# A change to a kernel

A Trainium2 kernel in raw Bass. Each change is traced through the code before it is run; then its result is given, and at the end why.

## The inputs

From the reference program:

~~~python
kernel_name = 'mk_perceiver_d1_seqx_r4_c825d0'
~~~

The reference program's inputs, by name, type and shape:

~~~text
x: float32 [32, 32, 1024]
ctx_4096: float32 [32, 257, 1024]
L0_xattn_Wq: float32 [1024, 1024]
L0_xattn_Wk: float32 [1024, 256]
L0_xattn_Wv: float32 [1024, 256]
L0_xattn_Wo: float32 [1024, 1024]
L0_attn_eta: float32 [1]
L0_ffn_gate_w: float32 [1024, 8]
L0_ffn_expert_w: float32 [8, 1024, 1024]
~~~

## The kernel

This version passes the check below. Parts that the changes do not touch are left out, as marked.

~~~python
from contextlib import ExitStack
import concourse.bass as bass
from concourse import mybir
ALU = mybir.AluOpType
ACT = mybir.ActivationFunctionType
AXX = mybir.AxisListType.X
F32 = mybir.dt.float32
F32R = mybir.dt.float32r
U32 = mybir.dt.uint32
I32 = mybir.dt.int32
P = 128
B = 32
SQ = 32
SK = 257
D = 1024
KC = D // P
# ... lines 17 to 19 left out
NT = B * SQ // P
# ... lines 21 to 23 left out
E = 8
SKP = SK + 1
PASSES = ((0, 0), (0, 1), (1, 0))
SLOT = KC * D
SLOT_BYTES = 4 * SLOT
HIGH0, HIGH1, LOW0, LOW1, STAGE = (i * SLOT_BYTES for i in range(5))
class Shared:
    def __init__(self, nc, ctx):
        sb = lambda *a: ctx.enter_context(nc.sbuf_tensor(*a))
        sem = lambda n: ctx.enter_context(nc.semaphore(n))
        self.ident = sb("ident", [P, P], F32)
        base = nc.sbuf_base
        sb("shared_map", [P, 4 * SLOT + 4 * D], F32)
        self.at = lambda name, offset, shape, dtype=F32: nc.alloc_sbuf_tensor_at(name, shape, dtype, offset=base + offset)
        self.wkv = [self.at("wkv_" + part, HIGH1 + i * SLOT_BYTES // 2, [P, KC, 2 * KV], F32R) for i, part in enumerate("hl")]
        self.cx = self.at("cx", STAGE, [P, 2, 2, D])
        self.oT = self.at("oT", HIGH0, [P, KC, B * SQ])
# ... lines 41 to 46 stand in the diff
        self.cl_loaded, self.cx_loaded = sem("cl_loaded"), [sem("cx_loaded0"), sem("cx_loaded1")]
        self.w_h_ready, self.w_l_ready = sem("w_h_ready"), sem("w_l_ready")
        self.idx = sb("idx", [P, 2, 2], I32)
        self.xg = self.at("xg", STAGE, [P, 2, D])
        self.idx_loaded, self.xg_loaded = sem("idx_loaded"), sem("xg_loaded")
def pipelined(eng, n, step, head=1, tail=1):
    assert head % 2 == 1
    pairs = (n - head - tail) // 2
    for t in range(head):
        step(t, t % 2)
    with eng.Fori(0, pairs) as i:
        step(2 * i + head, head % 2)
        step(2 * i + head + 1, (head + 1) % 2)
    for t in range(head + 2 * pairs, n):
        step(t, t % 2)
def wait_apart(eng, sem, value, passed):
    eng.wait_ge(sem, value)
    if not known(value):
        eng.sem_inc(passed, 1)
def known(t):
    return isinstance(t, int)
class Norm:
# ... lines 69 to 79 left out
    def on_vector(self, dve, t, out, src):
# ... lines 81 to 85 left out
        return dve.tensor_scalar(out, src, self.mean_var[:, 0:1], self.rstd[:, 0:1], ALU.subtract, ALU.mult)
# ... lines 87 to 94 left out
WKV_SPLIT = {NT - 3: range(KC // 2), NT - 2: range(KC // 2, KC)}
def queries(nc, sh, x, wq, wk, wv, context, q_dram, cl):
    with ExitStack() as ctx:
        sb = lambda *a: ctx.enter_context(nc.sbuf_tensor(*a))
        sem = lambda n: ctx.enter_context(nc.semaphore(n))
        ident, banks, wkv, cx, chunk_loaded, cx_loaded = sh.ident, sh.banks, sh.wkv, sh.cx, sh.chunk_loaded, sh.cx_loaded
        q_stored = sh.q_stored
        wkv_raw = sh.at("wkv_raw", STAGE, [P, KC, 2 * KV])
        wq_raw = sh.at("wq_raw", HIGH0, [P, KC, D])
        wq_s = [sh.at("wq_h", LOW0, [P, KC, D], F32R), sh.at("wq_l", LOW1, [P, KC, D], F32R)]
        x_in = sb("x_in", [P, 2, D], F32)
        xn = sb("xn", [P, 2, D], F32)
        xT = [sb("xT_h", [P, 2, D], F32R), sb("xT_l", [P, 2, D], F32R)]
        q_sb = sb("q_sb", [P, 2, D], F32)
        qT = [sb("qT_h", [P, 2, D], F32R), sb("qT_l", [P, 2, D], F32R)]
# ... lines 110 to 124 left out
        def _(sp):
# ... lines 126 to 128 left out
            for c in range(KC):
                sp.dma_start(wq_raw[:, c, :], wq[c * P:(c + 1) * P, :]).then_inc(chunk_loaded[c], 16)
# ... lines 131 to 134 left out
            def step(t, par):
                if not known(t) or t + 2 < NT:
                    sp.wait_ge(xn_ready, t + 1)
                    load_x(t + 2, par)
            pipelined(sp, NT, step, tail=3)
            sp.dma_start(cl[:, :], context[:, 2 * P, :]).then_inc(sh.cl_loaded, 16)
# ... lines 141 to 144 left out
        def _(pool):
# ... lines 146 to 150 left out
            pipelined(pool, NT, lambda t, par: norm.on_gpsimd(pool, t))
        @block.scalar
        def _(act):
            def xT_high(t, par):
                if not known(t) or t >= 2:
                    act.wait_ge(q_done, 2 * t - 2)
                for h in range(2):
                    act.wait_ge(xT_done, 2 * t + h + 1)
                    act.activation(xT[0][:, par, h * 512:(h + 1) * 512], xT_ps[h][:, :], ACT.Copy).then_inc(xT_h_ready, 1)
            xT_high(0, 0)
            for c in range(KC):
                act.wait_ge(chunk_loaded[c], 16)
                act.activation(wq_s[0][:, c, :], wq_raw[:, c, :], ACT.Copy).then_inc(wq_h_ready, 1)
            def step(t, par):
                if not known(t) or t + 1 < NT:
                    xT_high(t + 1, 1 - par)
                if known(t) and t in WKV_SPLIT:
                    for n in range(2):
                        act.wait_ge(wkv_loaded[n], 16)
                    for c in WKV_SPLIT[t]:
                        act.activation(wkv[0][:, c, :], wkv_raw[:, c, :], ACT.Copy).then_inc(wkv_h_ready, 1)
                for h in range(2):
# ... lines 173 to 175 left out
                    act.activation(q_sb[:, par, h * 512:(h + 1) * 512], q_ps[par][h][:, :], ACT.Copy).then_inc(q_copied, 1)
# ... lines 177 to 180 left out
            def store_q(t, par):
                act.wait_ge(qT_l_ready, t + 1)
                for part in range(2):
                    act.dma_start(q_dram[part, bass.ds(t, 1)].rearrange("a p n -> p (a n)"),
                                  qT[part][:, par, :].bitcast(F32)).then_inc(q_stored[par], 16)
            def qT_high(t, par):
                if not known(t) or t >= 2:
                    act.wait_ge(q_stored[par], (t - par) * 16)
                for h in range(2):
                    act.wait_ge(qT_done, 2 * t + h + 1)
                    o = act.activation(by_batch(qT[0][:, par, :])[:, 4 * h:4 * h + 4],
                                       qT_ps[h][:, :].rearrange("p (m b q) -> p m b q", m=4, q=SQ), ACT.Copy, scale=SCALE)
                    if h == 1:
                        o.then_inc(qT_h_ready, 1)
            pipelined(act, NT, step, head=3, tail=3)
# ... lines 196 to 199 left out
        def _(dve):
# ... lines 201 to 205 left out
            def xT_low(t, par):
                for h in range(2):
                    dve.wait_ge(xT_h_ready, 2 * t + h + 1)
                    dve.tensor_tensor(xT[1][:, par, h * 512:(h + 1) * 512], xT_ps[h][:, :],
                                      xT[0][:, par, h * 512:(h + 1) * 512].bitcast(F32), ALU.subtract).then_inc(xT_l_ready, 1)
            def qT_low(t, par):
# ... lines 212 to 214 left out
                for h in range(2):
                    for m in range(4):
                        o = dve.scalar_tensor_tensor(out=by_batch(qT[1][:, par, :])[:, 4 * h + m],
                                                     in0=qT_ps[h][:, m * P:(m + 1) * P].rearrange("p (b q) -> p b q", q=SQ),
                                                     scalar=SCALE, in1=by_batch(qT[0][:, par, :])[:, 4 * h + m].bitcast(F32),
                                                     op0=ALU.mult, op1=ALU.subtract)
# ... lines 221 to 224 left out
            for c in range(KC):
                dve.wait_ge(wq_h_ready, c + 1)
                dve.tensor_tensor(wq_s[1][:, c, :], wq_raw[:, c, :], wq_s[0][:, c, :].bitcast(F32), ALU.subtract).then_inc(wq_ready, 1)
            def step(t, par):
                if not known(t) or t + 1 < NT:
                    xT_low(t + 1, 1 - par)
                if not known(t) or t + 2 < NT:
                    normalize(t + 2, par)
                if known(t) and t in WKV_SPLIT:
                    for c in WKV_SPLIT[t]:
                        dve.wait_ge(wkv_h_ready, c + 1)
                        dve.tensor_tensor(wkv[1][:, c, :], wkv_raw[:, c, :], wkv[0][:, c, :].bitcast(F32),
                                          ALU.subtract).then_inc(wkv_l_ready, 1)
                if not known(t) or t >= 1:
                    qT_low(t - 1, 1 - par)
            pipelined(dve, NT, step, head=3, tail=3)
            qT_low(7, 1)
        @block.tensor
        def _(pe):
# ... lines 244 to 261 left out
            def step(t, par):
# ... lines 263 to 265 left out
                for k in range(KC):
                    if known(t) and t == 0:
                        pe.wait_ge(wq_ready, k + 1)
                    if k == 4 and (not known(t) or t + 1 < NT):
# ... lines 270 to 279 left out
            pipelined(pe, NT, step, head=3)
# ... lines 281 to 283 left out
def context_rows(context, b):
    return context[bass.ds(b, 1), 0:2 * P, :].rearrange("o (p a) n -> p (o a n)", a=2)
def slot_head(s):
    return s // 4, s % 4
def cat_index(s):
    j, g = slot_head(s)
    return 2 * g + j
def slot_cols(s):
    j, g = slot_head(s)
    return slice((4 * j + g) * DH, (4 * j + g + 1) * DH)
def over_batches(eng, step):
    pipelined(eng, B + 2, step, head=3, tail=5)
class Stages:
    def __init__(self, b):
        self.project = not known(b) or b < B
        self.next = not known(b) or b + 1 < B
        self.heads = not known(b) or 1 <= b <= B
        self.rest = not known(b) or b >= 2
# ... lines 302 to 309 stand in the diff
    with ExitStack() as ctx:
        sb = lambda *a: ctx.enter_context(nc.sbuf_tensor(*a))
        sem = lambda n: ctx.enter_context(nc.semaphore(n))
        ident, banks, wkv, cx, oT, wo_s, chunk_loaded, cx_loaded = (
            sh.ident, sh.banks, sh.wkv, sh.cx, sh.oT, sh.wo, sh.chunk_loaded, sh.cx_loaded)
        half = SLOT_BYTES // 2
        cT = [sh.at("cT_" + part, LOW0 + i * half, [P, 2, KC, 2 * P], F32R) for i, part in enumerate("hl")]
        kT = [sh.at("kT_" + part, LOW1 + i * half, [P, 2, 2, SKP], F32R) for i, part in enumerate("hl")]
        clT = [sh.at("clT_" + part, LOW1 + i * half + 16 * SKP, [P, KC, P], F32R) for i, part in enumerate("hl")]
        zeros = sh.at("zeros", LOW1 + 16 * SKP + 4 * KC * P, [P, 512])
        vl_sb = sh.at("vl_sb", LOW1 + half + 16 * SKP + 4 * KC * P, [B, KV])
        kl = [sh.at("kl_" + part, LOW1 + i * half + 16 * SKP + 4 * KC * P + 4 * 512, [P, 2, B], F32R) for i, part in enumerate("hl")]
        assert 16 * SKP + 4 * KC * P + 4 * 512 + 8 * B <= half
        wo_raw = [sh.at("wo_raw0", STAGE, [P, KC // 2, D]), sh.at("wo_raw1", LOW0, [P, KC // 2, D])]
        wo_loaded = lambda c: wo_raw[c // (KC // 2)][:, c % (KC // 2), :]
        kcat = sb("kcat", [P, 2, 4 * 2, SKP], F32R)
        qcat = sb("qcat", [P, 2, NG, REP * SQ], F32R)
        v_sb = sb("v_sb", [P, 2, 2, KV], F32)
# ... lines 328 to 360 left out
        def queries_stored(eng):
            for par in range(2):
                eng.wait_ge(sh.q_stored[par], 32 * NT // 2)
        block = ctx.enter_context(nc.Block())
        @block.sync
        def _(sp):
# ... lines 367 to 372 left out
            def step(b, par):
# ... lines 374 to 385 left out
                for part, ready in enumerate((kT_h_ready, kT_l_ready)):
                    if part == 0:
                        wait_apart(sp, klast_ready, 2 * b + 2, passed)
                    sp.wait_ge(ready, b + 1)
                    sp.dma_start(k_dram[part, par], kT[part][:, par, :, :].rearrange("p j n -> p (j n)").bitcast(F32)).then_inc(k_stored[part], 16)
                for part in range(2):
                    sp.wait_ge(k_stored[part], 16 * b + 16)
                    for c in (part, part + 2):
                        sp.dma_start(kcat[c * DH:(c + 1) * DH, par, :, :].rearrange("d (g j) n -> d g (j n)", g=4).bitcast(F32),
                                     k_dram[part, par].rearrange("(g d) n -> d g n", g=4)).then_inc(kcat_loaded[par], 16)
# ... lines 396 to 399 left out
            def load_wo(c):
                sp.dma_start(wo_loaded(c), wo[c * P:(c + 1) * P, :]).then_inc(chunk_loaded[c], 16)
            over_batches(sp, step)
        @block.gpsimd
        def _(pool):
            pool.memset(zeros[:, :], 0.0).then_inc(zeros_ready, 1)
            for part in range(2):
                pool.memset(clT[part][:, :, :].bitcast(F32), 0.0).then_inc(pads_ready, 1)
                pool.memset(kT[part][:, :, :, SK:SKP].bitcast(F32), 0.0).then_inc(pads_ready, 1)
# ... lines 409 to 411 left out
            def q_of_batch(b, part):
                return q_dram[part, bass.ds(b // BT, 1), :, bass.ds((b % BT) * NG * SQ, NG * SQ)].rearrange("o (g d) n -> d (o g) n", g=4)
            def step(b, par):
                st = Stages(b)
                if st.project:
# ... lines 417 to 419 left out
                    for part in range(2):
                        pool.tensor_copy(kT[part][:, par, :, SK - 1:SK], kl[part][:, :, bass.ds(b, 1)].bitcast(F32)).then_inc(klast_ready, 1)
# ... lines 422 to 434 left out
        def _(act):
            def context_high(b, par, m):
# ... lines 437 to 439 left out
                act.activation(cT[0][:, par, 2 * m:2 * m + 2, :].rearrange("p a n -> p (a n)"), cT_ps[m % 2][:, :], ACT.Copy).then_inc(cT_h_ready, 1)
            def copy_v(b, par):
# ... lines 442 to 444 left out
                act.activation(v_sb[:, par, :, :].rearrange("p a n -> p (a n)"), v_ps[:, :], ACT.Copy).then_inc(v_copied, 1)
            def split_wo(c):
                act.wait_ge(v_done, B)
                act.wait_ge(chunk_loaded[c], 32)
                act.activation(wo_s[0][:, c, :], wo_loaded(c), ACT.Copy).then_inc(wo_h_ready, 1)
            act.wait_ge(pads_ready, 4)
            act.wait_ge(clT_done, 1)
            act.activation(clT[0][:, :, 0:B], cT_ps[0][:, 0:KC * B].rearrange("p (k b) -> p k b", b=B), ACT.Copy).then_inc(clT_h_ready, 1)
            act.wait_ge(kvl_done, 2)
            act.activation(kl[0][:, :, :].rearrange("p j b -> p (j b)"), k_ps[:, 0:2 * B], ACT.Copy).then_inc(kl_h_ready, 1)
            act.activation(vl_sb[:, :], v_ps[0:B, 0:KV], ACT.Copy).then_inc(vl_copied, 1)
# ... lines 456 to 458 left out
            def step(b, par):
                st = Stages(b)
                for s in range(NG):
# ... lines 462 to 465 left out
                    if s == 3 and st.project:
# ... lines 467 to 469 left out
                        act.activation(kT[0][:, par, :, 0:2 * P], k_ps[:, :].rearrange("p (j n) -> p j n", j=2), ACT.Copy).then_inc(kT_h_ready, 1)
# ... lines 471 to 473 left out
                    if s == 1 and st.rest:
                        act.wait_ge(last_turned, b - 1)
                        act.activation(plT[:, :], v_ps[0:NG, 0:P], ACT.Copy).then_inc(last_copied, 1)
                    if s == 4 and st.rest:
                        act.wait_ge(o_done, b - 1)
                        act.activation(oT[:, :, bass.ds((b - 2) * SQ, SQ)],
                                       o_ps[:, 0:2 * P].rearrange("p (m q) -> p m q", q=SQ), ACT.Copy).then_inc(o_copied, 1)
# ... lines 481 to 488 left out
        def _(dve):
            def context_low(b, par, m):
                dve.wait_ge(cT_h_ready, 4 * b + m + 1)
                high = cT[0][:, par, 2 * m:2 * m + 2, :].rearrange("p a n -> p (a n)").bitcast(F32)
                dve.tensor_tensor(cT[1][:, par, 2 * m:2 * m + 2, :].rearrange("p a n -> p (a n)"), cT_ps[m % 2][:, :],
                                  high, ALU.subtract).then_inc(cT_l_ready, 1)
            dve.wait_ge(clT_h_ready, 1)
            dve.tensor_tensor(clT[1][:, :, 0:B], cT_ps[0][:, 0:KC * B].rearrange("p (k b) -> p k b", b=B),
                              clT[0][:, :, 0:B].bitcast(F32), ALU.subtract).then_inc(clT_l_ready, 1)
            dve.wait_ge(kl_h_ready, 1)
            dve.tensor_tensor(kl[1][:, :, :].rearrange("p j b -> p (j b)"), k_ps[:, 0:2 * B],
                              kl[0][:, :, :].rearrange("p j b -> p (j b)").bitcast(F32), ALU.subtract).then_inc(kl_l_ready, 1)
# ... lines 501 to 503 left out
            def normalize(a, ap, i):
# ... lines 505 to 507 left out
                dve.tensor_scalar(prob[:, ap, i, 0:SK], prob[:, ap, i, 0:SK], rsums[:, i:i + 1], None, ALU.mult).then_inc(prob_ready, 1)
            def step(b, par):
                st = Stages(b)
                for s in range(NG):
# ... lines 512 to 521 left out
                    if s == 3 and st.project:
# ... lines 523 to 525 left out
                        dve.tensor_tensor(kT[1][:, par, :, 0:2 * P], k_ps[:, :].rearrange("p (j n) -> p j n", j=2),
                                          kT[0][:, par, :, 0:2 * P].bitcast(F32), ALU.subtract).then_inc(kT_l_ready, 1)
                    if s % 2 == 1 and st.next:
                        context_low(b + 1, 1 - par, s // 2)
                    for c in wo_chunks(b, s):
                        if c == 0:
                            for part in range(2):
                                dve.wait_ge(k_stored[part], 16 * B)
                        dve.wait_ge(wo_h_ready, c + 1)
                        dve.tensor_tensor(wo_s[1][:, c, :], wo_loaded(c), wo_s[0][:, c, :].bitcast(F32), ALU.subtract).then_inc(wo_l_ready, 1)
            over_batches(dve, step)
        @block.tensor
        def _(pe):
# ... lines 539 to 593 left out
            pe.wait_ge(sh.cl_loaded, 16)
# ... lines 595 to 644 left out
                    if s == 7 and st.next:
                        pe.wait_ge(cT_l_ready, 4 * b + 6)
                        pe.wait_ge(kT_l_ready, b + 1)
                    project(b, par, s, True)
                    if s >= 2 and st.heads:
                        turn_prob(b - 1, 1 - par, s - 2)
                    if s % 2 == 0 and st.next:
                        transpose_context(b + 1, 1 - par, s // 2)
                    if s == 0 and st.project:
                        pe.wait_ge(cT_l_ready, 4 * b + 4)
                    project(b, par, s, False)
                    if s == 6 and st.heads:
                        times_values(b - 1, 1 - par, 0)
                    if s == 2 and st.rest:
                        times_values(b - 2, par, 1)
            over_batches(pe, step)
MT = 2 * NT + E - 1
# ... lines 662 to 675 stand in the diff
        yT = sb("yT", [P, D], F32)
        x3 = sb("x3", [P, 2, D], F32)
        n = sb("n", [P, 2, D], F32)
        x3z = n
        nT = sb("nT", [P, D], F32)
        gate_sb = sb("gate_sb", [P, KC, E], F32)
        eta_sb = sb("eta_sb", [P, 1], F32)
        low = sb("low", [P, 1], F32)
        prob = sb("prob2", [P, SQ], F32)
        psum_row = sb("psum_row", [P, 1], F32)
        scale = sb("scale", [P, 2, 1], F32)
        probT = sb("probT", [P, P], F32)
        logits = sb("logits", [P, E], F32)
        top = sb("top", [P, E], F32)
        top_i = sb("top_i", [P, E], U32)
        gap = sb("gap", [P, 1], F32)
        egap = sb("egap", [P, 1], F32)
# ... lines 693 to 695 left out
        before = sb("before", [P, E], F32)
        ranked = sb("ranked", [P, E], F32)
        row = sb("row", [P, 2, E], F32)
        slot = sb("slot", [P, 2 * NT], I32)
# ... lines 700 to 703 left out
        entries = sb("entries", [P, 4 * NT], I32)
        no_tokens = sb("no_tokens", [P, 2 * ROWS // P], I32)
        counts = sb("counts", [P, E], F32)
        steps128 = sb("steps128", [P, E, NT], F32)
        over = sb("over", [P, E, NT], F32)
# ... lines 709 to 716 left out
        e_f = sb("e_f", [1, 2, COLS], F32)
        f_f = sb("f_f", [1, 2, COLS], F32)
# ... lines 719 to 721 left out
        o_ps, t_ps, r_ps, g_ps, e_ps = banks[0:2], banks[2:4], banks[4:6], banks[6], banks[7]
        x_loaded = [sem("x2_loaded0"), sem("x2_loaded1")]
        small_loaded, slots_cleared = sem("small_loaded"), sem("slots_cleared")
        consts = sem("consts")
        ot_h_ready, ot_l_ready, xo_done, x2_ready, y_ready = sem("ot_h_ready"), sem("ot_l_ready"), sem("xo_done"), sem("x2_ready"), sem("y_ready")
        t_done, t_copied, g_done, low_ready, prob_ready, probT_ready = (
            sem("t_done"), sem("t_copied"), sem("g_done"), sem("low_ready"), sem("prob_ready"), sem("probT_ready"))
        psr_ready, scale_ready, r_done, z_ready, x3_ready, n_ready = (
            sem("psr_ready"), sem("scale_ready"), sem("r_done"), sem("z_ready"), sem("x3_ready"), sem("n_ready"))
        x3_stored = [sem("x3_stored0"), sem("x3_stored1")]
        gate_done, logits_ready, route, gap_ready, egap_ready, both_ready, rank_done, rows_ready = (
            sem("gate_done"), sem("logits_ready"), sem("route"), sem("gap_ready"), sem("egap_ready"), sem("both_ready"),
            sem("rank_done"), sem("rows_ready"))
        scattered, counted, plan, passed = sem("scattered"), sem("counted"), sem("plan"), sem("passed2")
        N_STEPS = NT + 3
        def steps(eng, step):
            pipelined(eng, N_STEPS, step, head=3, tail=4)
# ... lines 739 to 744 stand in the diff
            return 2 * t - 3
        @block.sync
        def _(sp):
            def load_x(t, par):
                sp.dma_start(x_in[:, par, :], x[bass.ts(t, P), :]).then_inc(x_loaded[par], 16)
            load_x(0, 0)
            load_x(1, 1)
            sp.dma_start(gate_sb[:, :, :], gate.rearrange("(c p) e -> p c e", p=P)).then_inc(small_loaded, 16)
            sp.dma_start(eta_sb[:, :], eta.rearrange("(a b) -> a b", a=1).to_broadcast([P, 1])).then_inc(small_loaded, 16)
            sp.wait_ge(consts, 10)
            sp.dma_start(slot_dram.rearrange("(p n) o -> p (n o)", p=P), no_tokens[:, :]).then_inc(slots_cleared, 16)
            def step(t, par):
# ... lines 757 to 765 stand in the diff
                    sp.dma_start(out[bass.ds((t - 2) * P, P), :], x3[:, par, :]).then_inc(x3_stored[par], 16)
            steps(sp, step)
            for par in range(2):
                sp.wait_ge(x3_stored[par], 32 * NT // 2)
        @block.gpsimd
        def _(pool):
            pool.memset(probT[:, :], 0.0).then_inc(consts, 1)
            pool.memset(ones[:, :], 1.0).then_inc(consts, 1)
            pool.memset(before[:, :], 0.0).then_inc(consts, 1)
            pool.iota(no_tokens[:, :], [[1, 2 * ROWS // P]], base=B * SQ, channel_multiplier=2 * ROWS // P).then_inc(consts, 1)
            pool.memset(zero8[:, :], 0.0).then_inc(consts, 1)
            pool.iota(expert_iota[:, :], [[1, E]], base=0, channel_multiplier=0, allow_small_or_imprecise_dtypes=True).then_inc(consts, 1)
            pool.iota(region[:, :], [[B * SQ, E]], base=0, channel_multiplier=0, allow_small_or_imprecise_dtypes=True).then_inc(consts, 1)
            pool.iota(entries[:, :].rearrange("p (t k c) -> p t k c", k=2, c=2)[:, :, :, 0], [[P, NT], [0, 2]], base=0,
                      channel_multiplier=1).then_inc(consts, 1)
            pool.iota(steps128[:, :, :], [[0, E], [P, NT]], base=0, channel_multiplier=0, allow_small_or_imprecise_dtypes=True).then_inc(consts, 1)
            pool.iota(tile_iota[:, :], [[1, COLS]], base=0, channel_multiplier=0, allow_small_or_imprecise_dtypes=True).then_inc(consts, 1)
            pool.wait_ge(consts, 10)
            pool.affine_select(out=earlier[:, :], in_=ones[:, :], compare_op=ALU.is_gt, fill=0.0, base=0,
# ... lines 785 to 804 left out
            def slot_of(t, c):
                return slot[:, bass.ds(2 * t + c, 1)]
# ... lines 807 to 810 left out
            pool.wait_ge(scattered, 16 * 2 * NT)
            pool.dma_start(sh.idx[:, 0, :], slot_dram[0:P, :]).then_inc(sh.idx_loaded, 16)
            pool.wait_ge(x2_ready, 2 * NT)
            for par in range(2):
                pool.wait_ge(x3_stored[par], 32 * NT // 2)
            pool.wait_ge(sh.idx_loaded, 16)
            pool.indirect_dma_start(sh.xg[:, 0, :], None, n_dram, bass.IndirectOffsetOnAxis(ap=sh.idx[:, 0, 0:1], axis=0),
                                    bounds_check=B * SQ - 1, oob_is_err=False).then_inc(sh.xg_loaded, 16)
        @block.scalar
        def _(act):
            def ot_high(t, par):
                if not known(t) or t >= 2:
                    act.wait_ge(xo_done, 2 * t - 2)
                act.activation(ot[0][:, par, :, :], oT[:, :, bass.ds(t * P, P)], ACT.Copy).then_inc(ot_h_ready, 1)
            ot_high(0, 0)
            def copy_turned(dst, number):
                for h in range(2):
                    act.wait_ge(t_done, 2 * number + h + 1)
                    act.activation(dst[:, h * 512:(h + 1) * 512], t_ps[h][:, :], ACT.Copy).then_inc(t_copied, 1)
            def step(t, par):
                if on(t, -1) and on(t, 0):
                    ot_high(t + 1, 1 - par)
                if on(t, 1):
                    if not known(t) or t >= 2:
                        act.wait_ge(g_done, t - 1)
                    copy_turned(yT, turned_before(t))
                if on(t, 2):
                    if not known(t) or t >= 3:
                        act.wait_ge(gate_done, t - 2)
                    copy_turned(nT, turned_before(t) + (1 if on(t, 1) else 0))
                if on(t, 3):
                    act.wait_ge(gap_ready, t - 2)
                    act.activation(egap[:, :], gap[:, :], ACT.Exp).then_inc(egap_ready, 1)
                if on(t, 1):
# ... lines 845 to 854 stand in the diff
            def ot_low(t, par):
                dve.wait_ge(ot_h_ready, t + 1)
                dve.tensor_tensor(ot[1][:, par, :, :], oT[:, :, bass.ds(t * P, P)], ot[0][:, par, :, :].bitcast(F32), ALU.subtract).then_inc(ot_l_ready, 1)
            ot_low(0, 0)
            dve.wait_ge(consts, 11)
            dve.wait_ge(small_loaded, 32)
            def step(t, par):
                if on(t, 1):
                    dve.wait_ge(x_loaded[1 - par], (t - 2 + par) * 8 + 16)
                    if not known(t) or t >= 3:
                        dve.wait_ge(x3_ready, 2 * (t - 3) + 2)
                    for h in range(2):
                        dve.wait_ge(xo_done, 2 * (t - 1) + h + 1)
                        dve.tensor_tensor(x2[:, 1 - par, h * 512:(h + 1) * 512], o_ps[h][:, :], x_in[:, 1 - par, h * 512:(h + 1) * 512], ALU.add).then_inc(x2_ready, 1)
                    dve.wait_ge(x2_ready, 2 * t)
                    norm2.on_vector(dve, t - 1, y[:, 1 - par, :], x2[:, 1 - par, :]).then_inc(y_ready, 1)
                if on(t, 2):
                    if not known(t) or t >= 4:
                        dve.wait_ge(x3_stored[par], (t - 2 - par) * 16)
                    wait_apart(dve, scale_ready, t - 1, passed)
                    for h in range(2):
                        dve.wait_ge(r_done, 2 * (t - 2) + h + 1)
                        dve.scalar_tensor_tensor(out=x3z[:, par, h * 512:(h + 1) * 512], in0=r_ps[h][:, :], scalar=scale[:, par, :],
                                                 in1=y[:, par, h * 512:(h + 1) * 512], op0=ALU.mult, op1=ALU.add).then_inc(z_ready, 1)
                if on(t, 3):
                    route_tile(t - 3)
                if on(t, 2):
                    dve.wait_ge(x3_ready, 2 * (t - 2) + 2)
# ... lines 883 to 891 stand in the diff
                    dve.wait_ge(g_done, t)
                    dve.tensor_reduce(low[:, :], g_ps[:, 0:SQ], AXX, ALU.min).then_inc(low_ready, 1)
                    dve.wait_ge(prob_ready, t)
                    dve.reciprocal(scale[:, 1 - par, :], psum_row[:, :]).then_inc(psr_ready, 1)
                    if not known(t) or t >= 2:
                        dve.wait_ge(r_done, 2 * (t - 1))
                    for b in range(BT):
                        q = slice(b * SQ, (b + 1) * SQ)
                        o = dve.transpose(probT[q, q], prob[q, :])
                    o.then_inc(probT_ready, 1)
                    dve.wait_ge(psr_ready, t)
                    dve.tensor_scalar(scale[:, 1 - par, :], scale[:, 1 - par, :], eta_sb[:, 0:1], None, ALU.mult).then_inc(scale_ready, 1)
            def chain(o, count):
                o.then_inc(route, 1)
                wait_apart(dve, route, count, passed)
            def route_tile(t):
                c = 12 * t
                dve.wait_ge(gate_done, t + 1)
                chain(dve.tensor_copy(logits[:, :], e_ps[:, 0:E]), c + 1)
                chain(dve.max(top[:, :], logits[:, :]), c + 2)
                dve.tensor_tensor(gap[:, :], top[:, 1:2], top[:, 0:1], ALU.subtract).then_inc(gap_ready, 1)
# ... lines 913 to 917 left out
            def rank_tile(t):
# ... lines 919 to 923 left out
                dve.tensor_tensor(weight[1], egap[:, :], weight[0], ALU.mult)
# ... lines 925 to 927 left out
                chain(dve.tensor_tensor(row[:, :, :], hot[:, :, :], ranked[:, :].unsqueeze(1).to_broadcast([P, 2, E]), ALU.mult), c + 10)
                chain(dve.tensor_reduce(slot_f[:, :], row[:, :, :], AXX, ALU.add), c + 11)
                chain(dve.tensor_copy(slot[:, bass.ds(2 * t, 2)], slot_f[:, :]), c + 12)
# ... lines 931 to 933 left out
            def then(o):
                pc[0] += 1
                o.then_inc(plan, 1)
                dve.wait_ge(plan, pc[0])
            dve.wait_ge(counted, 1)
            then(dve.tensor_copy(counts[:, :], e_ps[:, 0:E]))
            then(dve.tensor_tensor(over[:, :, :], counts[:, :].unsqueeze(2).to_broadcast([P, E, NT]), steps128[:, :, :], ALU.is_gt))
            then(dve.tensor_reduce(n_tiles[:, :], over[:, :, :], AXX, ALU.add))
            then(dve.tensor_scalar(n_tiles1[:, :], n_tiles[:, :], 1.0, None, ALU.max))
            then(dve.tensor_tensor_scan(first[:, :], n_tiles1[:, :], zero8[:, :], 0.0, ALU.add, ALU.add))
            then(dve.tensor_tensor(f_f[:, 0, :], tile_iota[:, :], first[0:1, E - 1:E].to_broadcast([1, COLS]), ALU.is_lt))
            then(dve.tensor_copy(tiles[:, 3, :], f_f[:, 0, :]))
            then(dve.tensor_copy(tiles[:, 4, :], first[0:1, E - 1:E].to_broadcast([1, COLS])))
            then(dve.tensor_tensor(first[:, :], first[:, :], n_tiles1[:, :], ALU.subtract))
            first_b = first[0:1, :].unsqueeze(1).to_broadcast([1, COLS, E])
            then(dve.tensor_tensor(reached[:, :, :], tile_iota[:, :].unsqueeze(2).to_broadcast([1, COLS, E]), first_b, ALU.is_ge))
            then(dve.tensor_tensor(start[:, :, :], reached[:, :, :], first_b, ALU.mult))
            then(dve.tensor_reduce(e_f[:, 0, :], reached[:, :, :], AXX, ALU.add))
            then(dve.tensor_reduce(e_f[:, 1, :], start[:, :, :], AXX, ALU.max))
            then(dve.tensor_scalar(f_f[:, 0, :], e_f[:, 0, :], -1.0, None, ALU.add))
            then(dve.tensor_tensor(f_f[:, 1, :], tile_iota[:, :], e_f[:, 1, :], ALU.subtract))
            then(dve.tensor_copy(tiles[:, 0, :], f_f[:, 0, :]))
            then(dve.tensor_copy(tiles[:, 1, :], f_f[:, 1, :]))
            then(dve.memset(only[:, :], 0.0))
# ... lines 958 to 963 stand in the diff
            then(dve.tensor_scalar(e_f[:, 0, :], f_f[:, 1, :], 1.0, None, ALU.is_equal))
            then(dve.tensor_tensor(e_f[:, 0, :], e_f[:, 0, :], e_f[:, 1, :], ALU.mult))
            then(dve.tensor_copy(tiles[:, 5, :], e_f[:, 0, :]))
            then(dve.tensor_copy(tiles[:, 6, :], only[:, :]))
        @block.tensor
        def _(pe):
            def product(t, par, unit):
                h = unit // 4
                if unit == 0:
                    pe.wait_ge(ot_l_ready, t + 1)
                if unit % 4 == 0 and (not known(t) or t >= 1):
                    pe.wait_ge(x2_ready, 2 * (t - 1) + h + 1)
                for k in range(unit % 4 * 2, unit % 4 * 2 + 2):
                    for m, (a, b) in enumerate(PASSES):
                        o = pe.matmul(o_ps[h][:, :], ot[a][:, par, k, :], wo_s[b][:, k, h * 512:(h + 1) * 512],
                                      start=(k == 0 and m == 0), stop=(k == KC - 1 and m == 2))
                if unit % 4 == 3:
                    o.then_inc(xo_done, 1)
# ... lines 982 to 1028 left out
            pe.wait_ge(rows_ready, NT)
            pe.matmul(e_ps[:, 0:E], ones[:, :], before[:, :], start=True, stop=True).then_inc(counted, 1)
def experts(nc, sh, expert_w, n_dram, slot_dram, out):
    with ExitStack() as ctx:
        sb = lambda *a: ctx.enter_context(nc.sbuf_tensor(*a))
        sem = lambda n: ctx.enter_context(nc.semaphore(n))
        ident, banks, w, tiles, chunk_loaded, w_h_ready, w_l_ready = (
            sh.ident, sh.banks, sh.w, sh.tiles, sh.chunk_loaded, sh.w_h_ready, sh.w_l_ready)
        raw = sb("raw", [P, KC, D], F32)
        gT = [sb("gT_h", [P, 2, D], F32R), sb("gT_l", [P, 2, D], F32R)]
        idx, xg, idx_loaded, xg_loaded = sh.idx, sh.xg, sh.idx_loaded, sh.xg_loaded
        idx_out = sb("idx_out", [P, 2, 2], I32)
        acc = sh.at("acc", STAGE + 8 * D, [P, 2, D])
        t_ps, y_ps = banks[0:2], [banks[2:4], banks[4:6]]
        gT_done, gT_h_ready, gT_l_ready = sem("gT_done"), sem("gT_h_ready"), sem("gT_l_ready")
        idx_out_loaded, acc_loaded, y_done, acc_ready, written = (
            sem("idx_out_loaded"), sem("acc_loaded"), sem("y_done"), sem("acc_ready"), sem("written"))
        passed = sem("passed3")
        def entry(eng, i, what, most):
            return eng.value_load(tiles[0:1, what, bass.ds(i, 1)], min_val=0, max_val=most)
        def steps(eng, step):
            def step_if_used(i, par):
                if known(i) and i < E:
                    step(i, par)
                else:
                    with eng.If(entry(eng, i, 3, 1) > 0):
                        step(i, par)
            pipelined(eng, MT, step_if_used, head=3, tail=2)
        block = ctx.enter_context(nc.Block())
        @block.sync
        def _(sp):
            def load_chunk(e, c):
                sp.dma_start(raw[:, c, :], expert_w[bass.ds(e, 1), c * P:(c + 1) * P, :].rearrange("o p n -> p (o n)")).then_inc(chunk_loaded[c], 16)
# ... lines 1062 to 1070 stand in the diff
        @block.gpsimd
        def _(pool):
            def first_row(i):
                e = entry(pool, i, 0, E - 1)
                j = entry(pool, i, 1, COLS - E)
                return pool.snap(e * (B * SQ) + j * P, min_val=0, max_val=ROWS - P)
            def load_idx(dst, i, par):
                return pool.dma_start(dst[:, par, :], slot_dram[bass.ds(first_row(i), P), :])
            def gather(i, par):
                wait_apart(pool, idx_loaded, 16 * i + 16, passed)
                pool.indirect_dma_start(xg[:, par, :], None, n_dram, bass.IndirectOffsetOnAxis(ap=idx[:, par, 0:1], axis=0),
                                        bounds_check=B * SQ - 1, oob_is_err=False).then_inc(xg_loaded, 16)
            load_idx(idx, 1, 1).then_inc(idx_loaded, 16)
            pool.wait_ge(xg_loaded, 16)
            gather(1, 1)
            load_idx(idx, 2, 0).then_inc(idx_loaded, 16)
            load_idx(idx_out, 0, 0).then_inc(idx_out_loaded, 16)
            pool.wait_ge(xg_loaded, 32)
# ... lines 1089 to 1108 left out
        def _(act):
            def rows_high(i, par):
                if not known(i) or i >= 2:
                    act.wait_ge(y_done, 2 * i - 2)
                for h in range(2):
                    act.wait_ge(gT_done, 2 * i + h + 1)
                    act.activation(gT[0][:, par, h * 512:(h + 1) * 512], t_ps[h][:, :], ACT.Copy).then_inc(gT_h_ready, 1)
            def split_high(e, slot, half):
                for c in range(half * KC // 2, (half + 1) * KC // 2):
                    act.wait_ge(chunk_loaded[c], 16 * e + 48)
                    act.activation(w[0][:, bass.ds(slot + c * D, D)], raw[:, c, :], ACT.Copy).then_inc(w_h_ready, 1)
            rows_high(0, 0)
            def step(i, par):
                e = entry(act, i, 0, E - 1)
                for half, what in ((1, 5), (0, 2), (1, 6)):
                    if what == 2:
                        rows_high(i + 1, 1 - par)
                    flag = entry(act, i, what, 1)
                    with act.If(flag > 0):
                        if half == 0 and (not known(i) or i >= 1):
                            act.wait_ge(y_done, 2 * i)
                        split_high(e + 1, (e + 1) % 2 * SLOT, half)
            steps(act, step)
        @block.vector
        def _(dve):
            def rows_low(i, par):
                for h in range(2):
# ... lines 1136 to 1146 stand in the diff
                for half, what in ((1, 5), (0, 2), (1, 6)):
                    if what == 2:
# ... lines 1149 to 1155 stand in the diff
                    cols = slice(h * 512, (h + 1) * 512)
                    dve.scalar_tensor_tensor(out=acc[:, par, cols], in0=y_ps[par][h][:, :], scalar=idx_out[:, par, 1:2].bitcast(F32),
                                             in1=acc[:, par, cols], op0=ALU.mult, op1=ALU.add).then_inc(acc_ready, 1)
            steps(dve, step)
        @block.tensor
        def _(pe):
            def turn(i, par):
                pe.wait_ge(xg_loaded, 16 * i + 16)
                for k in range(KC):
                    if k % 4 == 0 and (not known(i) or i >= 1):
                        pe.wait_ge(gT_l_ready, 2 * i - 1 + k // 4)
                    o = pe.transpose(t_ps[k // 4][:, k % 4 * P:(k % 4 + 1) * P], xg[:, par, k * P:(k + 1) * P], ident[:, :])
                    if k % 4 == 3:
                        o.then_inc(gT_done, 1)
            turn(0, 0)
            def step(i, par):
                e = entry(pe, i, 0, E - 1)
                slot = pe.snap(e % 2 * SLOT, min_val=0, max_val=SLOT)
                pe.wait_ge(w_l_ready, KC * e + KC)
# ... lines 1175 to 1177 left out
                for unit in range(KC):
# ... lines 1179 to 1181 left out
                    for k in range(unit % 4 * 2, unit % 4 * 2 + 2):
                        for n, (a, b) in enumerate(PASSES):
                            o = pe.matmul(y_ps[par][h][:, :], gT[a][:, par, k * P:(k + 1) * P],
                                          w[b][:, bass.ds(slot + (k * D + h * 512), 512)],
# ... lines 1186 to 1189 left out
def program(nc, x, context, wq, wk, wv, wo, eta, gate, expert_w, out):
    scratch = lambda name, shape, dt: nc.dram_tensor(name, shape, dt, kind="Internal").ap()
    q_dram = scratch("q_scratch", [2, NT, P, D], F32)
    k_dram = scratch("k_scratch", [2, 2, P, 2 * SKP], F32)
    vlast_dram = scratch("vlast_scratch", [B, NG, KV], F32)
    n_dram = scratch("n_scratch", [B * SQ, D], F32)
    slot_dram = scratch("slot_scratch", [ROWS, 2], I32)
    with ExitStack() as ctx:
        sh = Shared(nc, ctx)
        with nc.sbuf_tensor("cl", [B, D], F32) as cl:
            queries(nc, sh, x, wq, wk, wv, context, q_dram, cl)
            cross_attention(nc, sh, context, wo, q_dram, k_dram, vlast_dram, cl)
        mixing(nc, sh, x, eta, gate, expert_w, out, n_dram, slot_dram)
        experts(nc, sh, expert_w, n_dram, slot_dram, out)
def kernel(**inputs):
# ... lines 1205 to 1209 left out
    arrays = {
        "x": np.asarray(inputs["x"]).reshape(B * SQ, D),
        "context": np.asarray(inputs["ctx_4096"]),
        "wq": np.ascontiguousarray(np.asarray(wq).reshape(D, 2, 4, REP, DH).transpose(0, 1, 3, 2, 4).reshape(D, D)),
        "wk": np.asarray(inputs["L0_xattn_Wk"]),
        "wv": np.asarray(inputs["L0_xattn_Wv"]),
        "wo": np.ascontiguousarray(np.asarray(wo).reshape(2, 4, REP, DH, D).transpose(0, 2, 1, 3, 4).reshape(D, D)),
        "eta": np.asarray(inputs["L0_attn_eta"]),
        "gate": np.asarray(inputs["L0_ffn_gate_w"]),
        "expert_w": np.asarray(inputs["L0_ffn_expert_w"]),
# ... lines 1220 to 1222 left out
    out = nc.dram_tensor("out_x", (B * SQ, D), F32, kind="ExternalOutput").ap()
    program(nc, *args, out)
    r = run(nc, [{f"in_{k}": a for k, a in arrays.items()}], core_ids=[0])
    return r.results[0]["out_x"].reshape(B, SQ, D)
~~~

## The check

Each version is built for the chip and then run in the instruction-level simulator with its race detector on. The run must end, and the outputs must be finite and agree with the reference within bounds. A version can fail by a data race, a semaphore race, a deadlock, NaN or inf, wrong values, a read of memory that it has not written, or a refusal by the build. The simulator fills memory that was never written with NaN and refuses most reads of bytes that still belong to an earlier tile. The race detector takes semaphore waits and drains, with what follows from them, as order. Queue order serves between TensorE's matmuls and transposes, except in the row-tile case below; on another engine it does not order a compute instruction's write after an earlier compute instruction's read, whatever the distance. It also counts as data races, when nothing orders them, two engines on one PSUM bank and 32-partition quadrant, reads included; two matmuls from different row tiles of one tiling mode into one bank and quadrant; and two Pool instructions in which different Q7 cores both read or both write the same 16 partitions, the cores being counted from each operand's start partition. A wait on an engine's compute instruction covers its earlier compute instructions. Most reads of SBUF or PSUM bytes last written under another tensor's name are refused, padding included.

## Change 1, to the kernel above

~~~diff
--- before.py
+++ after.py
@@ -41,6 +41,7 @@
         self.wo = [self.at("wo_h", HIGH1, [P, KC, D], F32R), self.at("wo_l", LOW1, [P, KC, D], F32R)]
         self.w = [self.at("w_h", HIGH0, [P, 2 * SLOT], F32R), self.at("w_l", LOW0, [P, 2 * SLOT], F32R)]
         self.tiles = sb("tiles", [1, 7, COLS], I32)
+        self.first_raw = [self.at("expert0_raw", LOW0, [P, KC, D]), self.at("expert1_raw", LOW1, [P, KC, D])]
         self.banks = [ctx.enter_context(nc.psum_tensor(f"bank{i}", [P, 512], F32)) for i in range(8)]
         self.chunk_loaded = [sem(f"chunk_loaded{c}") for c in range(KC)]
         self.q_stored = [sem("q_stored0"), sem("q_stored1")]
@@ -302,8 +303,8 @@
 def wo_chunks(b, s):
     if known(b) and b == B and s >= 2:
         return [s - 2]
-    if known(b) and b == B + 1 and s == 4:
-        return [6, 7]
+    if known(b) and b == B + 1 and s in (1, 2):
+        return [s + 5]
     return []
 TURNED_BY_SCALAR = (1, 4, 6)
 def cross_attention(nc, sh, context, wo, q_dram, k_dram, vlast_dram, cl):
@@ -662,14 +663,19 @@
 AHEAD = 3
 COLS = MT + AHEAD
 ROWS = (E - 1) * B * SQ + (COLS - E + 1) * P
+def split_low(dve, sh, e, c):
+    high, low = (part[:, e * SLOT + c * D:e * SLOT + (c + 1) * D] for part in sh.w)
+    dve.wait_ge(sh.w_h_ready, KC * e + c + 1)
+    dve.tensor_tensor(low, sh.first_raw[e][:, c, :], high.bitcast(F32), ALU.subtract).then_inc(sh.w_l_ready, 1)
 def mixing(nc, sh, x, eta, gate, expert_w, out, n_dram, slot_dram):
     with ExitStack() as ctx:
         sb = lambda *a: ctx.enter_context(nc.sbuf_tensor(*a))
         sem = lambda n: ctx.enter_context(nc.semaphore(n))
         ident, banks, oT, wo_s, chunk_loaded = sh.ident, sh.banks, sh.oT, sh.wo, sh.chunk_loaded
         w_h_ready, w_l_ready, tiles = sh.w_h_ready, sh.w_l_ready, sh.tiles
-        raw = sh.at("expert0_raw", LOW0, [P, KC, D])
-        expert0 = [sh.w[part][:, 0:SLOT].rearrange("p (c n) -> p c n", n=D) for part in range(2)]
+        raw = sh.first_raw
+        first_experts = [[sh.w[part][:, e * SLOT:(e + 1) * SLOT].rearrange("p (c n) -> p c n", n=D) for part in range(2)]
+                         for e in range(2)]
         ot = [sb("ot_h", [P, 2, KC, P], F32R), sb("ot_l", [P, 2, KC, P], F32R)]
         x_in, x2 = sh.at("x_in2", STAGE, [P, 2, D]), sh.at("x2", STAGE + 8 * D, [P, 2, D])
         y = sb("y", [P, 2, D], F32)
@@ -739,6 +745,8 @@
         def on(t, lag):
             return not known(t) or 0 <= t - lag < NT
         block = ctx.enter_context(nc.Block())
+        def halves(n):
+            return [(n // 2, n % 2 * KC // 2 + c) for c in range(KC // 2)] if 0 <= n < 4 else []
         def turned_before(t):
             if known(t):
                 return sum((0 <= s - 1 < NT) + (0 <= s - 2 < NT) for s in range(t))
@@ -757,9 +765,12 @@
                 if (not known(t) or t >= 1) and (not known(t) or t + 1 < NT) and not (known(t) and t < 1):
                     sp.wait_ge(x2_ready, 2 * t)
                     load_x(t + 1, 1 - par)
-                if known(t) and t == 2:
+                if known(t) and t in (2, NT):
+                    e = int(t == NT)
+                    if e == 1:
+                        sp.wait_ge(xo_done, 2 * NT)
                     for c in range(KC):
-                        sp.dma_start(raw[:, c, :], expert_w[0, c * P:(c + 1) * P, :]).then_inc(chunk_loaded[c], 16)
+                        sp.dma_start(raw[e][:, c, :], expert_w[e, c * P:(c + 1) * P, :]).then_inc(chunk_loaded[c], 16)
                 if on(t, 2):
                     sp.wait_ge(n_ready, t - 1)
                     sp.dma_start(n_dram[bass.ds((t - 2) * P, P), :], n[:, par, :]).then_inc(x3_stored[par], 16)
@@ -845,10 +856,10 @@
                     act.wait_ge(low_ready, t)
                     act.activation(prob[:, :], g_ps[:, 0:SQ], ACT.Exp, bias=low[:, 0:1], scale=-1.0,
                                    accum_out=psum_row[:, :]).then_inc(prob_ready, 1)
-                for c in range(4 * (t - NT + 1), 4 * (t - NT + 2)) if known(t) and NT - 1 <= t <= NT else ():
+                for e, c in halves(t - (NT - 1)) if known(t) else ():
                     act.wait_ge(ot_l_ready, NT)
-                    act.wait_ge(chunk_loaded[c], 48)
-                    act.activation(expert0[0][:, c, :], raw[:, c, :], ACT.Copy).then_inc(w_h_ready, 1)
+                    act.wait_ge(chunk_loaded[c], 48 + 16 * e)
+                    act.activation(first_experts[e][0][:, c, :], raw[e][:, c, :], ACT.Copy).then_inc(w_h_ready, 1)
             steps(act, step)
         @block.vector
         def _(dve):
@@ -883,9 +894,8 @@
                     norm3.on_vector(dve, t - 2, n[:, par, :], x3[:, par, :]).then_inc(n_ready, 1)
                 if on(t, -1) and on(t, 0):
                     ot_low(t + 1, 1 - par)
-                for c in range(4 * (t - NT), 4 * (t - NT + 1)) if known(t) and NT <= t <= NT + 1 else ():
-                    dve.wait_ge(w_h_ready, c + 1)
-                    dve.tensor_tensor(expert0[1][:, c, :], raw[:, c, :], expert0[0][:, c, :].bitcast(F32), ALU.subtract).then_inc(w_l_ready, 1)
+                for e, c in halves(t - NT) if known(t) else ():
+                    split_low(dve, sh, e, c)
                 if on(t, 3):
                     rank_tile(t - 3)
                 if on(t, 1):
@@ -958,6 +968,8 @@
             then(dve.tensor_tensor(only[:, 0:COLS - 1], f_f[:, 0, 1:COLS], f_f[:, 0, 0:COLS - 1], ALU.is_gt))
             then(dve.tensor_scalar(e_f[:, 0, :], f_f[:, 1, :], 0.0, None, ALU.is_equal))
             then(dve.tensor_scalar(e_f[:, 1, :], f_f[:, 0, :], float(E - 1), None, ALU.is_lt))
+            then(dve.tensor_scalar(f_f[:, 0, :], f_f[:, 0, :], 0.0, None, ALU.is_gt))
+            then(dve.tensor_tensor(e_f[:, 1, :], e_f[:, 1, :], f_f[:, 0, :], ALU.mult))
             then(dve.tensor_tensor(f_f[:, 0, :], e_f[:, 0, :], e_f[:, 1, :], ALU.mult))
             then(dve.tensor_copy(tiles[:, 2, :], f_f[:, 0, :]))
             then(dve.tensor_tensor(only[:, :], only[:, :], f_f[:, 0, :], ALU.mult))
@@ -1062,9 +1074,9 @@
             sp.wait_ge(xg_loaded, 32)
             for c in range(KC):
                 if c >= 2:
-                    sp.wait_ge(chunk_loaded[c - 2], 64)
-                load_chunk(1, c)
-            with sp.Fori(2, E) as e:
+                    sp.wait_ge(chunk_loaded[c - 2], 80)
+                load_chunk(2, c)
+            with sp.Fori(3, E) as e:
                 for c in range(KC):
                     sp.wait_ge(w_l_ready, KC * e - KC + c + 1)
                     load_chunk(e, c)
@@ -1136,11 +1148,13 @@
                     dve.wait_ge(gT_h_ready, 2 * i + h + 1)
                     dve.tensor_tensor(gT[1][:, par, h * 512:(h + 1) * 512], t_ps[h][:, :],
                                       gT[0][:, par, h * 512:(h + 1) * 512].bitcast(F32), ALU.subtract).then_inc(gT_l_ready, 1)
-            def split_low(e, slot, half):
+            def split_lows(e, slot, half):
                 for c in range(half * KC // 2, (half + 1) * KC // 2):
                     dve.wait_ge(w_h_ready, KC * e + c + 1)
                     dve.tensor_tensor(w[1][:, bass.ds(slot + c * D, D)], raw[:, c, :],
                                       w[0][:, bass.ds(slot + c * D, D)].bitcast(F32), ALU.subtract).then_inc(w_l_ready, 1)
+            for c in range(KC // 2, KC):
+                split_low(dve, sh, 1, c)
             rows_low(0, 0)
             def step(i, par):
                 e = entry(dve, i, 0, E - 1)
@@ -1149,7 +1163,7 @@
                         rows_low(i + 1, 1 - par)
                     flag = entry(dve, i, what, 1)
                     with dve.If(flag > 0):
-                        split_low(e + 1, (e + 1) % 2 * SLOT, half)
+                        split_lows(e + 1, (e + 1) % 2 * SLOT, half)
                 wait_apart(dve, acc_loaded, 16 * i + 16, passed)
                 for h in range(2):
                     wait_apart(dve, y_done, 2 * i + h + 1, passed)
~~~

### Trace

1. Hunks in order.
- `Shared`: adds `first_raw`, which is `expert0_raw` at LOW0 and `expert1_raw` at LOW1, each [P, 8, 1024] F32.
- `wo_chunks`: at b == B+1, chunks 6 and 7 move from s = 4 to s = 1 and s = 2.
- `split_low`: new DVE helper that reads `first_raw[e]` and `w_h`, writes `w_l`, waits `w_h_ready` and increments `w_l_ready`. `mixing` now has `raw` as a pair and `first_experts`.
- `halves(n)`: index helper for expert and chunk.
- Sync, mixing: at t = NT a second load of eight chunks into LOW1 on `chunk_loaded[c]`, after `xo_done`.
- Scalar: splits at t = 7..10. Vector: splits at t = 8..10.
- Plan: masks e_f row 1 with expert > 0.
- Sync, experts: the first load is expert 2 (waits of 80), and the loop starts at 3.
- Vector, experts: chunks 4..7 of expert 1 are split first; the old helper is renamed `split_lows`.

2. Bytes. SLOT is 8·1024 = 8192 elements, or 32 KiB. HIGH0 = 0, HIGH1 = 32 KiB, LOW0 = 64 KiB, LOW1 = 96 KiB, STAGE = 128 KiB. `expert1_raw` ends at 128 KiB, inside the map. No space is added, since these are placed views.

3. `wo_chunks`. At b = 33, s = 1 gives [6] and s = 2 gives [7]; b = 32, s = 2..7 gives 0..5. Chunks remain in order 0..7, so `wo_h_ready, c + 1` still counts correctly. Could the earlier chunks overwrite live bytes? High chunks lie at HIGH1 and low ones at LOW1. `split_wo` waits `v_done` at B, and DVE waits both `k_stored` at c == 0. Chunks 0..5 already wrote these tensors under those waits. The remaining question is LOW1 chunks 6 and 7, at 24..32 KiB in the slot. The second half of LOW1 starts at 16 KiB with `kT_l` (16·258 = 4128 bytes), `clT_l` (4096 bytes), then `vl_sb` (at most 2048 bytes reserved) and `kl_l` (256 bytes), ending near 26.3 KiB. Chunk 6 covers 24..28 KiB and thus touches the last bytes of `clT_l`, `vl_sb` and `kl_l`. The last `kl` read is Pool's copy for b = 31, whose `klast_ready` precedes the k stores that DVE awaited with `k_stored` at 16·B. The `vl_sb` reader is not printed, but the prologue fills `vl_copied` and the `vlast_dram` name points to an early store. No failure is shown by printed lines.

4. Mixing step counts. N_STEPS is 11; head 3, tail 4, so pairs = 2. Known t are 0, 1, 2 and 7..10; the loop covers 3..6. Scalar uses `halves(t - 7)`: t = 7 gives expert 0 chunks 0..3, t = 8 expert 0 chunks 4..7, t = 9 expert 1 chunks 0..3, t = 10 expert 1 chunks 4..7. Vector uses `halves(t - 8)`: t = 8, 9 expert 0 and t = 10 expert 1 chunks 0..3. The experts prologue does 4..7. `w_h_ready` ends at 16 and `w_l_ready` at 16, as PE's `KC * e + KC` for e = 1 requires.

5. Are the overwritten bytes free? LOW1 holds `wo_l` and HIGH1 holds `wo_h`; the printed reader is `product`. It increments `xo_done` at units 3 and 7, two per tile, so 16 after tile 7. Sync waits `xo_done, 2 * NT` before the DMA, and Scalar waits for that DMA before writing HIGH1. The Trainium skill states that matmuls complete in program order, so 16 covers all reads. This closes for data. In `split_low`, `low` for e = 1 starts at LOW0 + 4·(8192 + 1024c), exactly the bytes of `first_raw[1][:, c, :]`; same-index in-place subtraction is sound, and the names read are those last written.

6. Deadlock at the new wait? Tile 7's product needs `ot_l_ready` 8 (DVE step 6) and `x2_ready` 13, 14 (DVE step 7). DVE step 7 needs `x3_stored[1]` at (7−2−1)·16 = 64, the stores of tiles 1 and 3, which Sync issued by step 5. Nothing printed needs Sync step 8 first. DVE step 10 needs `w_h_ready` 12 from Scalar step 9. No cycle.

7. Semaphore `chunk_loaded[c]` in mixing. Values: wq 16, wo 32, expert 0 48, expert 1 64. Expert 0's DMAs are issued at Sync t = 2, expert 1's at t = 8. Scalar waits `chunk_loaded[c], 48 + 16 * e`. Question: has Scalar passed its wait for 48 on chunk c before expert 1's DMA may add to that semaphore?
- Sync at t = 8 waits only `xo_done` 16 before `dma_start(raw[e]...)`. It never waits `chunk_loaded` at 48. Its earlier waits include `n_ready` 6 at step 7 and `x2_ready` values of earlier tiles.
- Scalar waits 48 for chunks 4..7 at the end of its step 8. Before that in the same step comes `copy_turned(yT, ...)` for tile 7. That needs y of tile 7, hence `x2` of tile 7, hence `xo_done` 15 and 16.
- Therefore the wait for 48 on chunks 4..7 stands after the very event that releases Sync. Sync's new DMA and that wait are unordered on every schedule. PE lines left out cannot reverse this, since Scalar step 8 itself depends on `xo_done` 16.

8. Does issue on one Sync queue save it? The Trainium skill's DMA page says completion is not FIFO per issuing engine, and that two DMAs in flight sharing one semaphore can let a wait pass on the later DMA's early increments. With 32 as the base, parts of expert 0's sixteen and expert 1's sixteen can together reach 48 if both loads are in flight at once. In that case the wait can be met by different increments. That expert 0's loads were issued six steps earlier is, taken alone, likelihood, not order. The other chunk reuses show the order: in experts' loop, Sync waits `w_l_ready` for chunk c of the previous expert, which follows Scalar's `chunk_loaded` wait.

9. Chunks 0..3: Scalar waits 48 at the end of step 7. Nothing printed makes xo_done 16 follow that point either.

10. Remaining places. Plan: `only` is computed before `f_f[:, 0]` becomes the > 0 flag, `tiles[0]` was already copied, and `f_f[:, 0]` is rewritten as the product next; rows 2, 5 and 6 are all masked for expert 0. Experts: expert 2 takes `chunk_loaded` to 80 = 16·2 + 48; loop e = 3 waits `w_l_ready` 17 for chunk 0, the end of expert 2's use of it. Expert 2 goes to slot 0 after `y_done` 2i, when expert 0 is finished. These close.

11. Weighing: data placement, counts and flags hold. The one fault is the second load on `chunk_loaded[c]`, whose increments no line orders with Scalar's wait for 48; for chunks 4..7 this is certain on every schedule. In simulated time the values are probably right, so the forecast is a report of a semaphore race.

Verdict before the run: it fails with a semaphore race (chance of passing: 12 in 100).

### Result

The version passed the check.

## Why change 1 passed

A near version read memory that it had not written, or went out of bounds:

~~~text
RuntimeError: Attempt to read data for sbuf tensor expert1_raw_2_8753 (id: 123) accessed memory that's potentially conflicting with
  - expert1_raw_4429 (line 37, 
~~~

From that version to this one:

~~~diff
--- before.py
+++ after.py
@@ -42,4 +42,5 @@
         self.w = [self.at("w_h", HIGH0, [P, 2 * SLOT], F32R), self.at("w_l", LOW0, [P, 2 * SLOT], F32R)]
         self.tiles = sb("tiles", [1, 7, COLS], I32)
+        self.first_raw = [self.at("expert0_raw", LOW0, [P, KC, D]), self.at("expert1_raw", LOW1, [P, KC, D])]
         self.banks = [ctx.enter_context(nc.psum_tensor(f"bank{i}", [P, 512], F32)) for i in range(8)]
         self.chunk_loaded = [sem(f"chunk_loaded{c}") for c in range(KC)]
@@ -663,8 +664,8 @@
 COLS = MT + AHEAD
 ROWS = (E - 1) * B * SQ + (COLS - E + 1) * P
-def split_low(dve, sh, e, c, raw):
+def split_low(dve, sh, e, c):
     high, low = (part[:, e * SLOT + c * D:e * SLOT + (c + 1) * D] for part in sh.w)
     dve.wait_ge(sh.w_h_ready, KC * e + c + 1)
-    dve.tensor_tensor(low, raw[:, c, :], high.bitcast(F32), ALU.subtract).then_inc(sh.w_l_ready, 1)
+    dve.tensor_tensor(low, sh.first_raw[e][:, c, :], high.bitcast(F32), ALU.subtract).then_inc(sh.w_l_ready, 1)
 def mixing(nc, sh, x, eta, gate, expert_w, out, n_dram, slot_dram):
     with ExitStack() as ctx:
@@ -673,5 +674,5 @@
         ident, banks, oT, wo_s, chunk_loaded = sh.ident, sh.banks, sh.oT, sh.wo, sh.chunk_loaded
         w_h_ready, w_l_ready, tiles = sh.w_h_ready, sh.w_l_ready, sh.tiles
-        raw = [sh.at("expert0_raw", LOW0, [P, KC, D]), sh.at("expert1_raw", LOW1, [P, KC, D])]
+        raw = sh.first_raw
         first_experts = [[sh.w[part][:, e * SLOT:(e + 1) * SLOT].rearrange("p (c n) -> p c n", n=D) for part in range(2)]
                          for e in range(2)]
@@ -895,5 +896,5 @@
                     ot_low(t + 1, 1 - par)
                 for e, c in halves(t - NT) if known(t) else ():
-                    split_low(dve, sh, e, c, raw[e])
+                    split_low(dve, sh, e, c)
                 if on(t, 3):
                     rank_tile(t - 3)
@@ -1153,7 +1154,6 @@
                     dve.tensor_tensor(w[1][:, bass.ds(slot + c * D, D)], raw[:, c, :],
                                       w[0][:, bass.ds(slot + c * D, D)].bitcast(F32), ALU.subtract).then_inc(w_l_ready, 1)
-            raw1 = sh.at("expert1_raw_2", LOW1, [P, KC, D])
             for c in range(KC // 2, KC):
-                split_low(dve, sh, 1, c, raw1)
+                split_low(dve, sh, 1, c)
             rows_low(0, 0)
             def step(i, par):
~~~

The near version's run pins the name of the raw bytes. Chunks 4 to 7 of expert 1 are loaded and split high in `mixing`, but split low at the start of `experts`. There the near version made a second tensor, `raw1 = sh.at("expert1_raw_2", LOW1, [P, KC, D])`, and read bytes that Sync's DMA had written as `expert1_raw`; the message names both. The check's rule decides: most reads of bytes last written under another tensor's name are refused, and this one was. Here `self.first_raw` makes the tensor once, and `split_low` reads `sh.first_raw[e][:, c, :]` in both blocks.

Reuse of the memory also holds. `sp.wait_ge(xo_done, 2 * NT)` puts the load into LOW1 after the last printed read of `wo_l`, and Scalar's writes into HIGH1 follow that load. `w_h_ready` and `w_l_ready` both stand at 16 once the first two experts are split.

Expert 1's load shares `chunk_loaded[c]` with expert 0's, and no printed line orders it after Scalar's wait for 48. The detector reported nothing. Why it accepts this is not shown. The DMA page warns against two DMAs in flight on one semaphore; whether these two loads can be in flight at once is not worked out here.

The trace in hindsight. Steps 7 and 8 led to the wrong forecast, and step 11 took the missing order, which it rightly calls certain for chunks 4 to 7, for a fault that the run would report. The missing order is real in the printed lines: Sync waits `xo_done` 16, and Scalar's wait for 48 on chunks 4 to 7 follows that same event. What was assumed is that the detector must report it. Expert 0's loads leave at `t == 2` and expert 1's at `t == NT`, from the same engine, into the same semaphores and with equal shapes. Step 8 left out the page's stronger sentence, that each SDMA engine's increment lands after all its earlier writes. A mixed count of 48 then needs some engines to finish both loads before others finish the first. The page still gives no order across engines.

Step 5 did close the hazard that the near version met, though in half a sentence and without following the name into `experts`.

To carry over. When a split or load is carried over from one block to the next, check that the later read uses the same tensor object that the writer used, not a new name at the same address.
